# A change to a kernel

A Trainium2 kernel in raw Bass for eight cores. Each change is traced through the code before it is run; then its result is given, and at the end why.

## The inputs

From the reference program:

~~~python
kernel_name = 'mk_sandwich_d1_jaxref_1024_8283ee'
def setup_inputs(seed: int = 0):
    np.random.seed(seed)
    _w = jnp.asarray
    def _L0_attn_setup():
        import jax, jax.numpy as jnp
        import numpy as np
        D_MODEL = 1024
        N_HEADS = 16
        HEAD_DIM = 64
        WINDOW = 512
        ROPE_BASE = 10000.0
        def _rope_tables(L, hd, dtype):
            inv_freq = 1.0 / ROPE_BASE ** (jnp.arange(0, hd, 2, dtype=jnp.float32) / hd)
            freqs = jnp.arange(L, dtype=jnp.float32)[:, None] * inv_freq[None, :]
            cos = jnp.repeat(jnp.cos(freqs), 2, axis=-1).astype(dtype)
            sin = jnp.repeat(jnp.sin(freqs), 2, axis=-1).astype(dtype)
            return (cos, sin)
        def _rotate_half(x):
            x1 = x[..., ::2]
            x2 = x[..., 1::2]
            return jnp.stack((-x2, x1), axis=-1).reshape(x.shape)
        key = jax.random.key(seed)
        k1, k2, k3 = jax.random.split(key, 3)
        x = jax.random.normal(k1, (1, 4096, D_MODEL), jnp.float32)
        w_qkv = jax.random.normal(k2, (D_MODEL, 3 * D_MODEL), jnp.float32) * 0.02
        w_out = jax.random.normal(k3, (D_MODEL, D_MODEL), jnp.float32) * 0.02
        return {'x': x, 'w_qkv': w_qkv, 'w_out': w_out}
    _L0_attn_in = _L0_attn_setup()
    def _L0_ffn_setup():
        import jax, jax.numpy as jnp
        import numpy as np
        DIM = 1024
        def _reference_tuple_inner(x, W_r, W_k, W_v, mu_r, mu_k):
            B, T, C = x.shape
            x_prev = jnp.concatenate([jnp.zeros((B, 1, C), x.dtype), x[:, :-1, :]], axis=1)
            xr = mu_r * x + (1.0 - mu_r) * x_prev
            xk = mu_k * x + (1.0 - mu_k) * x_prev
            r = jax.nn.sigmoid(jnp.einsum('btc,dc->btd', xr, W_r))
            k = jnp.einsum('btc,dc->btd', xk, W_k)
            k_act = jnp.square(jax.nn.relu(k))
            out = r * jnp.einsum('btc,dc->btd', k_act, W_v)
            new_state = x[:, -1, :]
            return (out, new_state)
        key = jax.random.key(seed)
        ks = jax.random.split(key, 6)
        B, T, C = (8, 2048, DIM)
        x = jax.random.normal(ks[0], (B, T, C), dtype=jnp.float32)
        s = 1.0 / np.sqrt(C)
        W_r = jax.random.uniform(ks[1], (C, C), jnp.float32, -s, s)
        W_k = jax.random.uniform(ks[2], (C, C), jnp.float32, -s, s)
        W_v = jax.random.uniform(ks[3], (C, C), jnp.float32, -s, s)
        mu_r = jax.random.uniform(ks[4], (C,), jnp.float32)
        mu_k = jax.random.uniform(ks[5], (C,), jnp.float32)
        return {'x': x, 'W_r': W_r, 'W_k': W_k, 'W_v': W_v, 'mu_r': mu_r, 'mu_k': mu_k}
    _L0_ffn_in = _L0_ffn_setup()
    _d = {
        "L0_attn_x": _L0_attn_in["x"],
        "L0_attn_w_qkv": _L0_attn_in["w_qkv"],
        "L0_attn_w_out": _L0_attn_in["w_out"],
        "L0_ffn_W_r": _L0_ffn_in["W_r"],
        "L0_ffn_W_k": _L0_ffn_in["W_k"],
        "L0_ffn_W_v": _L0_ffn_in["W_v"],
        "L0_ffn_mu_r": _L0_ffn_in["mu_r"],
        "L0_ffn_mu_k": _L0_ffn_in["mu_k"],
    }
    _x0 = _d["L0_attn_x"]
    _d["L0_attn_x"] = jax.random.normal(jax.random.fold_in(jax.random.key(seed), 1), (4, 4096, 1024), dtype=_x0.dtype)
    del _x0
    return _d
~~~

## The kernel

This version passes the check below. Parts that the changes do not touch are left out, as marked.

~~~python
import numpy as np
import ml_dtypes
import concourse.bass as bass
import concourse.mybir as mybir
from concourse.bass_utils import run_bass_kernel_spmd
from contextlib import ExitStack
F32 = mybir.dt.float32
BF16 = mybir.dt.bfloat16
AF = mybir.ActivationFunctionType
ALU = mybir.AluOpType
AX = mybir.AxisListType
bfloat16 = ml_dtypes.bfloat16
D = 1024
NH = 16
HD = 64
EXT = 2560
NT = 20
QT0 = 3
NQ = NT - QT0
OUT_T = 2048
MASKV = -1e30
EPS = 1e-5
R = 6
XR = 5
RV = 6
PR = 4
TS = 16
SEMS = (
# ... lines 29 to 31 left out
    "mv1", "rstd1", "xln", "mm", "free0", "free1", "free2", "free3", "free4", "free5", "free6", "free7", "nat",
    "sc", "mx", "ex", "pt0", "pt1", "pt2", "pt3", "av", "oev",
    "mv2", "rstd2", "nb2", "t1n", "x2",
    "ld0", "ld1", "ld2", "ld3", "ld4", "mix0", "res0", "res1", "res2", "res3", "res4", "res5", "mv3", "rstd3", "xl2", "dif", "mix", "relu", "sig", "mv4", "rstd4", "nb4", "t2", "ob", "obv", "nbv", "store0", "store1", "store2", "store3", "store4", "store5",
)
MM_SLOT = {"x": -2, "k0": 1, "k1": 2, "q0": 3, "kt": 5, "q1": 6, "v0": 8, "qt": 9, "v1": 11, "ot": 40,
           "w0": 44, "w1": 47}
STEP_SLOT = {"xload": -17, "tabload": -21, "stats1": -8, "rstd1": -7, "norm1": -6, "stats2a": 46,
             "stats2b": 48, "rstd2": 48, "nb2": 49, "apply2": 51, "add2": 52, "spill": 54}
HEAD_SLOT = {
# ... lines 42 to 52 left out
KG = 27
QG = 37
V0_SLOT = {"0": 59, "1": 60, "2": 62, "3": 64}
S_OFF = 12
EX_LAG = 2
PT_LAG = 3
AV_LAG = 9
OEV_LAG = 10
# ... lines 61 to 64 left out
UNITS = [("fk", 0), ("fk", 1), ("fk", 2), ("fk", 3), ("fk", 4), ("fk", 5), ("fk", 6), ("fk", 7), ("fr", 0), ("fr", 1),
         ("fr", 2), ("fr", 3), ("fv", 0), ("fv", 1), ("fr", 4), ("fr", 5), ("fv", 2), ("fv", 3), ("fr", 6),
         ("fr", 7), ("fv", 4), ("fv", 5), ("fv", 6), ("fv", 7)]
EARLY_SLOT = {"stats3": 54, "rstd3": 56, "norm3": 58, "tx": 60}
MASK_OFF = 7
ITEM0 = {1: 320, 2: 345, 3: 369}
ITEM_STEP = {1: 3, 2: 2, 3: 3}
ITEM_SLOT = {"ld": -6, "stats3": -1, "rstd3": -1, "norm3": 1, "tx": 3}
MIX_START = {1: 337, 2: 358, 3: 382}
MIX_STEP = {1: 3, 2: 3, 3: 3}
DIF0 = 182
DIF_STEP = 16
POOL_STEP = 3
DIF_LEAD = 3
OUT_LAG = {"ff": 2, "rstd4": 2, "nb4": 3, "t2": 3, "ob": 5, "store": 12, "res": 0}
WF_SLOT = {"wfk": 305, "wfr": 316, "wfv": 327}
WF_STEP = 2
CAST0 = 80
CAST_STEP = 8
FULL_SLOT = 334
SPLIT = 640
HEAD_END = 59
N_FIRST = -30
def slot_table():
    table = {}
# ... lines 90 to 107 left out
        sup, o = divmod(i - 1, 4)
        for what, off in ITEM_SLOT.items():
            table[(what, ITEM0[sup] + ITEM_STEP[sup] * o + off)] = i
    for c in range(8):
        for sup in range(1, 4):
            n = MIX_START[sup] + MIX_STEP[sup] * c // 2
            table[("mix", n)] = 8 * sup + c
            table[("dif", n - DIF_LEAD)] = 8 * sup + c
        table[("dif", DIF0 + DIF_STEP * c)] = c
        for step in range(4):
            table[("pmix", DIF0 + DIF_STEP * c + POOL_STEP * (step + 1))] = 4 * c + step
    for sup in range(4):
# ... lines 120 to 138 left out
AT = slot_table()
N_LAST = max(max(n for what, n in AT), TS * (NT - 1) + S_OFF + 15 + max(AV_LAG, OEV_LAG)) + 1
def tile_at(n, what):
    return AT.get((what, n))
HEAD_USES = {}
MM_ORDER = ("x", "k0", "k1", "q0", "kt", "q1", "vc", "v0", "qt", "v1", "ot", "w0", "w1", "tx", "fk", "fr", "fv")
def mm_units():
    table, uses, open_uses, count = {}, {}, {}, 0
# ... lines 147 to 172 left out
MMI = mm_units()
def rope_units():
    table = {}
    for n in range(N_FIRST, N_LAST):
        for i, kind in enumerate(("k0", "k1", "q0", "q1")):
            t = tile_at(n, kind)
            if t is not None:
                table[(t, i)] = len(table)
    return table
ROPE = rope_units()
def mm_no(kind, t):
    return MMI[(kind, t)][0] + 1
def pair_no(t, p):
    return (t - QT0) * 8 + p
def head_at(n, lag):
    t, h = divmod(n - lag - S_OFF, TS)
    return (t, h) if QT0 <= t < NT else None
def head_no(t, h):
    return (t - QT0) * 16 + h
def group_no(t, g):
    return (t - QT0) * 2 + g
def rope_no(t, i):
    return ROPE[(t, i)]
def build_nc():
    nc = bass.Bass("TRN2", target_bir_lowering=False)
    d_x = nc.dram_tensor("x_ext", [EXT, D], F32, kind="ExternalInput").ap()
    d_wqkv = nc.dram_tensor("wqkv", [D, 3 * D], F32, kind="ExternalInput").ap()
    d_wout = nc.dram_tensor("wout", [D, D], F32, kind="ExternalInput").ap()
    d_wr = nc.dram_tensor("wr", [D, D], F32, kind="ExternalInput").ap()
    d_wk = nc.dram_tensor("wk", [D, D], F32, kind="ExternalInput").ap()
    d_wv = nc.dram_tensor("wv", [D, D], F32, kind="ExternalInput").ap()
    d_tabs = nc.dram_tensor("tabs", [128, EXT], F32, kind="ExternalInput").ap()
    d_mus = nc.dram_tensor("mus", [128, 16], F32, kind="ExternalInput").ap()
    d_consts = nc.dram_tensor("consts", [128, 8], F32, kind="ExternalInput").ap()
    d_ident = nc.dram_tensor("ident", [128, 128], BF16, kind="ExternalInput").ap()
    d_mq = nc.dram_tensor("mq", [128, 5 * 640], BF16, kind="ExternalInput").ap()
    d_out = nc.dram_tensor("out", [OUT_T, D], F32, kind="ExternalOutput").ap()
    d_wff = nc.dram_tensor("wff", [3, D, D], BF16, kind="Internal").ap()
    d_spill = nc.dram_tensor("x2spill", [NQ * 128, D], F32, kind="Internal").ap()
    es = ExitStack()
    S = {n: es.enter_context(nc.semaphore(n)) for n in SEMS}
# ... lines 214 to 220 left out
    with es:
        consts = es.enter_context(nc.sbuf_tensor("sb_consts", [128, 8], F32))
        mus = es.enter_context(nc.sbuf_tensor("sb_mus", [128, 16], F32))
        ident = es.enter_context(nc.sbuf_tensor("sb_ident", [128, 128], BF16))
        wbig = es.enter_context(nc.sbuf_tensor("wbig", [128, 24 * 1024], BF16))
        CE = consts[:, 2:3]
        CH = consts[:, 3:4]
        def wslice(base, c, lo, n):
            return wbig[:, base * 8192 + c * 1024 + lo:base * 8192 + c * 1024 + lo + n]
        with ExitStack() as p1:
            def sb(name, shape, dt):
                return p1.enter_context(nc.sbuf_tensor(name, shape, dt))
# ... lines 233 to 241 left out
            x2T = sb("x2T", [128, 2 * 8 * 520], BF16)
# ... lines 243 to 246 left out
            PT = sb("PT", [128, PR * 1280], BF16)
# ... lines 248 to 254 left out
            st1 = sb("st1", [128, 32], F32)
            st2 = sb("st2", [128, 32], F32)
            st3 = sb("st3", [128, 32], F32)
            st4 = sb("st4", [128, 32], F32)
            PS = p1.enter_context(nc.psum_tensor("PS", [128, 4096], F32))
# ... lines 260 to 272 left out
            xr_half = (xr0[:, 0:4096], PT[:, 0:4096])
            x2_home = (0, 0, 4160, 0)
            mixf = xl2a.ap().bitcast(F32)
            ffb = sneg[:, 0:2048]
            kTf = kT.ap().bitcast(F32)
            rb = qEO.ap().bitcast(F32)
            vf = v_nat.ap().bitcast(F32)
            def mm_col(kind, t):
                return MMI[(kind, t)][1] * 512
            def empty_sem(kind, t):
                return S["free%d" % MMI[(kind, t)][1]]
            def empty_cnt(kind, t):
                return MMI[(kind, t)][2] + 1
            def wait_bank(pe, kind, t):
                bank, uses = MMI[(kind, t)][1:]
                if uses > 0:
                    pe.wait_ge(S["free%d" % bank], uses)
                if bank < 4 and uses == HEAD_USES.get(bank, 0):
                    pe.wait_ge(S["mx"], NQ * 16)
            def wait_head(pe, bank):
                if HEAD_USES.get(bank, 0) > 0:
                    pe.wait_ge(S["free%d" % bank], HEAD_USES[bank])
            def xsem(t):
                return S[("x0", "x1", "x2r", "x3", "x4")[t % XR]]
            def ptsem(pr):
                return S["pt%d" % (pr % PR)]
            def tabsem(t):
                return S["tab%d" % (t % 4)]
            def spsem(t):
                return S["spA"] if t % 2 == 0 else S["spB"]
            def odd_even_cnt(t, first):
                return 16 * ((t - first) // 2 + 1)
            def x_tile(t):
                return xb[:, (t % XR) * 1024:(t % XR) * 1024 + 1024]
            def xlt_part(t, lo, n):
                if t < 2:
                    return t1h[:, t * 1024 + lo:t * 1024 + lo + n]
                if t < 4:
                    return (onat if t == 2 else oTs)[:, lo:lo + n]
                return xlt[:, (t % 2) * 1024 + lo:(t % 2) * 1024 + lo + n]
            def stat(tab, t, k, n):
                return tab[:, (t % 2) * 16 + k:(t % 2) * 16 + k + n]
# ... lines 315 to 328 left out
            def x2_tile(i):
                if i < 5:
                    return x_tile(i + QT0)
                if i < 9:
                    home = (tmpAB, tmpAB, xb, xb)[i - 5]
                    j = (i - 5) % 2
                else:
                    j = (i - 9) % 3 - 1
                    home = xb if j < 0 else tmpAB
                    j = 2 if j < 0 else j
                return home[:, j * 1024:(j + 1) * 1024]
            def xl2_part(i, lo, n):
                if i < 5:
                    return xl2a[:, lo:lo + n]
                return kqnat[:, (i % 2) * 1024 + lo:(i % 2) * 1024 + lo + n]
            def res_tile(g):
                return (kTf if g % 6 < 3 else vf)[:, (g % 3) * 1024:(g % 3) * 1024 + 1024]
            def stat2(tab, i, k, n):
                return tab[:, (i % 2) * 16 + k:(i % 2) * 16 + k + n]
            def spilled(eng, i):
                eng.wait_ge(spsem(i + QT0), odd_even_cnt(i + QT0, QT0))
            def sync_program(sync):
                for dst, src in ((consts, d_consts), (ident, d_ident), (mus, d_mus)):
                    sync.dma_start(out=dst[:], in_=src).then_inc(S["setup"], 16)
                for n in range(N_FIRST, N_LAST):
# ... lines 354 to 421 left out
                    g = tile_at(n, "res")
# ... lines 423 to 433 left out
                    if g is not None:
                        if g == 15:
                            sync.wait_ge(S["obv"], 1)
                            sync.dma_start(out=d_out[g * 128:(g + 1) * 128, 0:SPLIT],
                                           in_=res_tile(g)[:, 0:SPLIT]).then_inc(S["store3"], 16)
                        lo = SPLIT if g == 15 else 0
                        sync.wait_ge(S["ob"], g + 1)
                        sync.dma_start(out=d_out[g * 128:(g + 1) * 128, lo:1024], in_=res_tile(g)[:, lo:1024]).then_inc(
                            S["store%d" % (g % 6)], 16)
                for g in range(10, 16):
                    sync.wait_ge(S["store%d" % (g % 6)], 16 * (g // 6 + 1) + (16 if g == 15 else 0))
            def transposes(pe, kind, t, src, base):
                col = 2 * mm_col(kind, t)
                for c in range(8):
                    last = pe.transpose(PSb[:, col + c * 128:col + (c + 1) * 128],
                                        src[:, base + c * 128:base + (c + 1) * 128], ident[:])
                last.then_inc(S["mm"], 1)
            def product(pe, kind, t, base, lo):
                col = mm_col(kind, t)
                for c in range(8):
                    last = pe.matmul(PSf[:, col:col + 512], xlt_part(t, c * 128, 128),
                                     wslice(base, c, lo, 512), start=(c == 0), stop=(c == 7))
                last.then_inc(S["mm"], 1)
            def inputs(pe, t):
                wait_bank(pe, "x", t)
                pe.wait_ge(S["xln"], t + 1)
                transposes(pe, "x", t, xln, (t % 2) * 1024)
            def partial(pe, kind, t, base, lo, cc):
                col = mm_col(kind, t)
                for c in (2 * cc, 2 * cc + 1):
                    last = pe.matmul(PSf[:, col:col + 512], xlt_part(t, c * 128, 128),
                                     wslice(base, c, lo, 512), start=(c == 0), stop=(c == 7))
                if cc == 3:
                    last.then_inc(S["mm"], 1)
            def head_keys(pe):
                for cc in range(4):
                    pe.wait_ge(S["wk%d" % cc], 16)
                    for t in range(3):
                        if cc == 0:
                            wait_bank(pe, "k0", t)
                            wait_bank(pe, "k1", t)
                            pe.wait_ge(empty_sem("x", t), empty_cnt("x", t))
                        partial(pe, "k0", t, 1, 0, cc)
                        partial(pe, "k1", t, 1, 512, cc)
                    if cc == 1:
                        inputs(pe, 3)
            def head_queries(pe):
                for cc in range(4):
                    pe.wait_ge(S["wq%d" % cc], 16)
                    if cc == 0:
                        wait_bank(pe, "q0", QT0)
                        wait_bank(pe, "q1", QT0)
                    partial(pe, "q0", QT0, 0, 0, cc)
                    partial(pe, "q1", QT0, 0, 512, cc)
            def head_values(pe, cc):
                pe.wait_ge(S["wv%d" % cc], 16)
                if cc == 0:
                    wait_bank(pe, "v0", 0)
                    wait_bank(pe, "v1", 0)
                partial(pe, "v0", 0, 2, 0, cc)
                partial(pe, "v1", 0, 2, 512, cc)
# ... lines 495 to 498 left out
                    pe.wait_ge(empty_sem("qt", t), empty_cnt("qt", t))
# ... lines 500 to 532 left out
            def tensor_program(pe):
                pe.wait_ge(S["setup"], 48)
                for n in range(N_FIRST, N_LAST):
# ... lines 536 to 562 left out
                    t = tile_at(n, "q1")
# ... lines 564 to 573 left out
                    t = tile_at(n, "qt")
# ... lines 575 to 608 left out
                    i = tile_at(n, "tx")
# ... lines 610 to 618 left out
                    if u is not None:
# ... lines 620 to 622 left out
                        if u == 0:
                            pe.wait_ge(S["mix0"], 32)
                        elif j == 0:
                            pe.wait_ge(S["mix"], sup)
                        wait_bank(pe, "fk", u)
                        col = mm_col("fk", u)
                        for c in range(8):
                            last = pe.matmul(PSf[:, col:col + 512], wslice(1, c, j * 128, 128),
                                             xk_home[sup][:, c * 512:c * 512 + 512], start=(c == 0), stop=(c == 7))
                        last.then_inc(S["mm"], 1)
                    u = tile_at(n, "fr")
                    if u is not None:
                        sup, j = divmod(u, 8)
                        o, h = divmod(j, 2)
                        if u == 0:
                            pe.wait_ge(S["wfr"], 64)
                        wait_bank(pe, "fr", u)
                        col = mm_col("fr", u)
                        for c in range(8):
                            last = pe.matmul(PSf[:, col:col + 512],
# ... lines 643 to 691 left out
            def stats3(ve, i):
                if i < 5:
                    ve.wait_ge(S["x2"], i + 1)
                else:
                    ve.wait_ge(S["ld%d" % ((i - 5) % 5)], 16 * ((i - 5) // 5 + 1))
                ve.bn_stats(stat2(st3, i, 0, 6), x2_tile(i)[:, 0:512])
                ve.bn_stats(stat2(st3, i, 6, 6), x2_tile(i)[:, 512:1024])
                ve.drain()
                ve.bn_aggr(stat2(st3, i, 12, 2), stat2(st3, i, 0, 12)).then_inc(S["mv3"], 1)
            def norm3(ve, i):
                ve.wait_ge(S["rstd3"], i + 1)
                if 1 <= i < 5:
                    ve.wait_ge(S["mm"], mm_no("tx", i - 1))
                elif i >= 7:
                    ve.wait_ge(S["mm"], mm_no("tx", i - 2))
                elif i >= 5:
                    ve.wait_ge(S["mm"], mm_no("qt", NT - 1))
                ve.tensor_scalar(xl2_part(i, 0, 1024), x2_tile(i), stat2(st3, i, 12, 1),
                                 stat2(st3, i, 14, 1), ALU.subtract, ALU.mult).then_inc(S["xl2"], 1)
            def mix_chunk(ve, u):
                sup, c = divmod(u, 8)
                cur = x2_home[sup]
                if c == 0:
                    ve.wait_ge(empty_sem("tx", 4 + 4 * sup), empty_cnt("tx", 4 + 4 * sup))
                    if sup == 1:
                        ve.wait_ge(S["av"], NQ * 8)
                        for pr in range(NQ * 8 - PR, NQ * 8):
                            ve.wait_ge(ptsem(pr), 16 * (pr // PR + 1))
                    if sup >= 2:
                        ve.wait_ge(S["mm"], mm_no("fr", (sup - 2) * 8 + 7))
                d = xr_half[sup % 2][:, c * 512:(c + 1) * 512]
                xp = bass.AP(x2T, cur + c * 520 + 7, [[8320, 128], [1, 512]])
                ve.wait_ge(S["dif"], u + 1)
                ve.scalar_tensor_tensor(xk_home[sup][:, c * 512:(c + 1) * 512], d, mus[:, 8 + c:9 + c], xp,
                                        ALU.mult, ALU.add)
                last = ve.scalar_tensor_tensor(d, d, mus[:, c:c + 1], xp, ALU.mult, ALU.add)
                if c == 7:
                    last.then_inc(S["mix"], 1)
            def difference(gp, u):
                sup, c = divmod(u, 8)
                cur = x2_home[sup]
                if c == 0:
                    gp.wait_ge(empty_sem("tx", 4 + 4 * sup), empty_cnt("tx", 4 + 4 * sup))
                    if sup == 1:
                        gp.wait_ge(S["av"], NQ * 8)
                    if sup >= 2:
                        gp.wait_ge(S["mm"], mm_no("fr", (sup - 2) * 8 + 7))
                        gp.tensor_copy(bass.AP(x2T, cur + 7, [[8320, 128], [520, 8], [1, 1]]),
                                       bass.AP(x2T, x2_home[sup - 1] + 519, [[8320, 128], [520, 8], [1, 1]]))
                        gp.drain()
                gp.tensor_tensor(xr_half[sup % 2][:, c * 512:(c + 1) * 512],
                                 bass.AP(x2T, cur + c * 520 + 8, [[8320, 128], [1, 512]]),
                                 bass.AP(x2T, cur + c * 520 + 7, [[8320, 128], [1, 512]]),
                                 ALU.subtract).then_inc(S["dif"], 1)
            def pool_mix(gp, v):
                c, step = divmod(v, 4)
                d = xr_half[0][:, c * 512:(c + 1) * 512]
                xp = bass.AP(x2T, c * 520 + 7, [[8320, 128], [1, 512]])
                if step == 0:
                    gp.wait_ge(S["dif"], c + 1)
                    if c == 0:
                        gp.wait_ge(S["mm"], mm_no("tx", 4))
                if v > 0:
                    gp.wait_ge(S["mix0"], v)
                if step == 0:
                    gp.tensor_scalar(mixf[:], d, mus[:, 8 + c:9 + c], 1.0, ALU.mult, ALU.mult).then_inc(S["mix0"], 1)
                elif step == 1:
                    gp.tensor_tensor(xk_home[0][:, c * 512:(c + 1) * 512], mixf[:], xp,
                                     ALU.add).then_inc(S["mix0"], 1)
                elif step == 2:
                    gp.tensor_scalar(mixf[:], d, mus[:, c:c + 1], 1.0, ALU.mult, ALU.mult).then_inc(S["mix0"], 1)
                else:
                    gp.tensor_tensor(d, mixf[:], xp, ALU.add).then_inc(S["mix0"], 1)
                    if c == 7:
                        gp.wait_ge(S["mix0"], 32)
                        gp.tensor_copy(bass.AP(x2T, 7, [[8320, 128], [520, 8], [1, 1]]),
                                       bass.AP(x2T, 519, [[8320, 128], [520, 8], [1, 1]])).then_inc(S["mix0"], 1)
            def ff_out(ve, u):
                g, h = divmod(u, 2)
                col = mm_col("fv", u)
                ve.wait_ge(S["mm"], mm_no("fv", u))
                ve.wait_ge(S["sig"], u + 1)
                if u == 0:
                    ve.wait_ge(S["ex"], NQ * 16)
                if h == 0 and g >= 2:
                    ve.wait_ge(S["ob"], g - 1)
                fo = (g % 2) * 1024 + h * 512
                ve.tensor_tensor(ffb[:, fo:fo + 512], PSf[:, col:col + 512],
                                 rb[:, (u % 4) * 512:(u % 4) * 512 + 512], ALU.mult).then_inc(empty_sem("fv", u), 1)
                ve.drain()
                ve.bn_stats(stat2(st4, g, 6 * h, 6), ffb[:, fo:fo + 512])
                if h == 1:
                    ve.drain()
                    ve.bn_aggr(stat2(st4, g, 12, 2), stat2(st4, g, 0, 12)).then_inc(S["mv4"], 1)
            def vector_program(ve):
                for n in range(N_FIRST, N_LAST):
# ... lines 788 to 831 left out
                    if t is not None:
                        ve.wait_ge(empty_sem("w1", t), empty_cnt("w1", t))
                        ve.bn_stats(stat(st2, t, 6, 6), t1[:, 512:1024])
                        ve.drain()
                        ve.bn_aggr(stat(st2, t, 12, 2), stat(st2, t, 0, 12)).then_inc(S["mv2"], 1)
                    i = tile_at(n, "norm3")
                    if i is not None:
                        norm3(ve, i)
                    i = tile_at(n, "stats3")
                    if i is not None:
# ... lines 842 to 845 left out
                    g = tile_at(n, "nb4")
                    if g == 15:
# ... lines 848 to 851 left out
                        ve.tensor_scalar(left, left, stat2(st4, g, 12, 1), stat2(st4, g, 14, 1),
                                         ALU.subtract, ALU.mult)
                        ve.wait_ge(S["res3"], 16 * (g // 6 + 1))
                        ve.drain()
                        ve.tensor_tensor(res_tile(g)[:, 0:SPLIT], res_tile(g)[:, 0:SPLIT], left,
                                         ALU.add).then_inc(S["obv"], 1)
                    u = tile_at(n, "mix")
                    if u is not None:
                        mix_chunk(ve, u)
            def rstd_of(sc, tab, t, done):
                sc.activation(stat(tab, t, 14, 1), stat(tab, t, 13, 1), AF.Ln, bias=CE, scale=1.0)
                sc.drain()
                sc.activation(stat(tab, t, 14, 1), stat(tab, t, 14, 1), AF.Exp, bias=0.0, scale=CH).then_inc(S[done], 1)
# ... lines 865 to 880 left out
            def x2T_out(sc, i):
                col = 2 * mm_col("tx", i)
                sc.wait_ge(S["mm"], mm_no("tx", i))
                src = PSb[:, col:col + 1024].rearrange("p (c f) -> p c f", c=8)
                if i == 0:
                    dst = bass.AP(x2T, 7, [[8320, 128], [520, 8], [1, 1]])
                    src = src[:, :, 127:128]
                else:
                    sup, o = divmod(i - 1, 4)
                    if o == 0 and sup == 1:
                        sc.wait_ge(S["mix0"], 33)
                    if o == 0 and sup == 2:
                        sc.wait_ge(S["mm"], mm_no("fk", 7))
                    if o == 0 and sup == 3:
                        sc.wait_ge(S["mix"], 1)
                        sc.wait_ge(S["dif"], 17)
                    dst = bass.AP(x2T, x2_home[sup] + 8 + o * 128, [[8320, 128], [520, 8], [1, 128]])
                sc.activation(dst, src, AF.Copy).then_inc(empty_sem("tx", i), 1)
            def kact_out(sc, u):
                sup, j = divmod(u, 8)
                col = mm_col("fk", u)
                sc.wait_ge(S["mm"], mm_no("fk", u))
                sc.activation(PSf[:, col:col + 512], PSf[:, col:col + 512], AF.Relu).then_inc(S["relu"], 1)
                sc.wait_ge(S["relu"], u + 1)
                if sup > 0 and j == 0:
                    sc.wait_ge(S["mm"], mm_no("fv", sup * 8 - 1))
                sc.activation(kaT[:, j * 512:(j + 1) * 512], PSf[:, col:col + 512],
                              AF.Square).then_inc(empty_sem("fk", u), 1)
            def sig_out(sc, u):
                col = mm_col("fr", u)
                r = rb[:, (u % 4) * 512:(u % 4) * 512 + 512]
                sc.wait_ge(S["mm"], mm_no("fr", u))
                if u == 0:
                    sc.wait_ge(S["mx"], NQ * 16)
                if u >= 4:
                    sc.wait_ge(empty_sem("fv", u - 4), empty_cnt("fv", u - 4))
                sc.activation(r, PSf[:, col:col + 512], AF.Exp, bias=0.0, scale=-1.0).then_inc(empty_sem("fr", u), 1)
                sc.drain()
                sc.activation(r, r, AF.Ln, bias=1.0, scale=1.0)
                sc.drain()
                sc.activation(r, r, AF.Exp, bias=0.0, scale=-1.0).then_inc(S["sig"], 1)
            def scalar_program(sc):
                sc.wait_ge(S["setup"], 48)
                for n in range(N_FIRST, N_LAST):
# ... lines 925 to 950 left out
                    t = tile_at(n, "qt")
# ... lines 952 to 957 left out
                                      AF.Copy).then_inc(empty_sem("qt", t), 1)
# ... lines 959 to 963 left out
                    for h, kind in enumerate(("w0", "w1")):
                        t = tile_at(n, kind)
                        if t is not None:
                            col = mm_col(kind, t)
                            sc.wait_ge(S["mm"], mm_no(kind, t))
                            if t > QT0 and h == 0:
                                sc.wait_ge(S["x2"], t - QT0)
                            sc.activation(t1[:, h * 512:h * 512 + 512], PSf[:, col:col + 512],
                                          AF.Copy).then_inc(empty_sem(kind, t), 1)
                    u = tile_at(n, "fk")
                    if u is not None:
                        kact_out(sc, u)
                    u = tile_at(n, "fr")
                    if u is not None:
                        sig_out(sc, u)
                    i = tile_at(n, "tx")
                    if i is not None:
                        x2T_out(sc, i)
                    t = tile_at(n, "rstd1")
                    if t is not None:
                        sc.wait_ge(S["mv1"], t + 1)
                        rstd_of(sc, st1, t, "rstd1")
                    t = tile_at(n, "rstd2")
                    if t is not None:
                        sc.wait_ge(S["mv2"], t - QT0 + 1)
                        rstd_of(sc, st2, t, "rstd2")
                    t = tile_at(n, "apply2")
                    if t is not None:
                        sc.wait_ge(S["nb2"], t - QT0 + 1)
                        sc.activation(t1[:], t1[:], AF.Identity, bias=stat(st2, t, 15, 1),
                                      scale=stat(st2, t, 14, 1)).then_inc(S["t1n"], 1)
                    i = tile_at(n, "rstd3")
                    if i is not None:
                        sc.wait_ge(S["mv3"], i + 1)
                        rstd_of(sc, st3, i, "rstd3")
                    g = tile_at(n, "rstd4")
                    if g is not None:
                        sc.wait_ge(S["mv4"], g + 1)
                        rstd_of(sc, st4, g, "rstd4")
                    g = tile_at(n, "t2")
                    if g is not None:
                        fo = (g % 2) * 1024 + (SPLIT if g == 15 else 0)
                        end = (g % 2) * 1024 + 1024
                        if g == 15:
                            sc.wait_ge(S["nbv"], 1)
                        else:
                            sc.wait_ge(S["nb4"], g + 1)
                        sc.activation(ffb[:, fo:end], ffb[:, fo:end], AF.Identity,
                                      bias=stat2(st4, g, 15, 1), scale=stat2(st4, g, 14, 1)).then_inc(S["t2"], 1)
            def weight_load(gp, dst, src, sem, chunks=True):
                for c in range(4):
                    gp.dma_start(out=dst[:, 2 * c:2 * c + 2, :], in_=src[:, 2 * c:2 * c + 2, :]).then_inc(
                        S[sem + str(c) if chunks else sem], 16)
            def gpsimd_program(gp):
# ... lines 1018 to 1026 left out
                for n in range(N_FIRST, N_LAST):
                    for i, kind in ((0, "k0"), (1, "k1"), (2, "q0"), (3, "q1")):
                        t = tile_at(n, kind)
                        if t is not None:
# ... lines 1031 to 1034 left out
                            if i == 0 and t > 1:
                                gp.wait_ge(S["mm"], mm_no("kt", 0 if t == 2 else t - 1))
                            if i == 2:
                                gp.wait_ge(S["mm"], mm_no("qt", t - 1) if t > QT0 else mm_no("kt", 1))
                            gp.tensor_tensor(dst[:, (i % 2) * 512:(i % 2) * 512 + 512], tmpA[:, toff:toff + 512],
                                             tmpB[:, toff:toff + 512], ALU.add).then_inc(S["nat"], 1)
                    t = tile_at(n, "nb2")
                    if t is not None:
                        gp.wait_ge(S["rstd2"], t - QT0 + 1)
                        gp.tensor_scalar(stat(st2, t, 15, 1), stat(st2, t, 12, 1), stat(st2, t, 14, 1), -1.0,
                                         ALU.mult, ALU.mult).then_inc(S["nb2"], 1)
                    u = tile_at(n, "dif")
                    if u is not None:
                        difference(gp, u)
                    v = tile_at(n, "pmix")
                    if v is not None:
                        pool_mix(gp, v)
                    t = tile_at(n, "add2")
                    if t is not None:
                        gp.wait_ge(S["t1n"], t - QT0 + 1)
                        gp.tensor_tensor(x_tile(t), x_tile(t), t1[:], ALU.add).then_inc(S["x2"], 1)
                    i = tile_at(n, "cast")
# ... lines 1057 to 1059 left out
                                     in_=(d_wk, d_wr, d_wv)[m][r * 128:(r + 1) * 128, :]).then_inc(
                            S[("castk", "castr", "castv")[m]], 16)
                    g = tile_at(n, "nb4")
                    if g is not None and g < 15:
                        gp.wait_ge(S["rstd4"], g + 1)
                        gp.tensor_scalar(stat2(st4, g, 15, 1), stat2(st4, g, 12, 1), stat2(st4, g, 14, 1), -1.0,
                                         ALU.mult, ALU.mult).then_inc(S["nb4"], 1)
                    g = tile_at(n, "ob")
                    if g is not None:
                        lo = SPLIT if g == 15 else 0
                        fo = (g % 2) * 1024
                        gp.wait_ge(S["t2"], g + 1)
                        gp.wait_ge(S["res%d" % (g % 6)], 16 * (g // 6 + 1))
                        gp.tensor_tensor(res_tile(g)[:, lo:1024], res_tile(g)[:, lo:1024], ffb[:, fo + lo:fo + 1024],
                                         ALU.add).then_inc(S["ob"], 1)
            with nc.Block() as block:
                block.sync(sync_program)
                block.tensor(tensor_program)
# ... lines 1078 to 1101 left out
    mus = np.zeros((128, 16), np.float32)
# ... lines 1103 to 1106 left out
def _consts_for(half):
    consts = np.zeros((128, 8), np.float32)
    consts[:, 2] = EPS
    consts[:, 3] = -0.5
    return consts
def _tabs_for(pos):
    p = np.maximum(pos, 0).astype(np.float64)
    inv_freq = 1.0 / 10000.0 ** (np.arange(0, HD, 2, dtype=np.float64) / HD)
    fr = p[:, None] * inv_freq[None, :]
    cos = np.cos(fr)
    sin = np.sin(fr)
    t = np.zeros((EXT, 128), np.float32)
    t[:, 0:32] = cos
    t[:, 32:64] = cos
    t[:, 64:96] = -sin
    t[:, 96:128] = sin
    return t
def _tabs_sbufmajor(t):
    out = np.zeros((128, EXT), np.float32)
    for j in range(NT):
        out[:, j * 128:(j + 1) * 128] = t[j * 128:(j + 1) * 128, :]
    return out
def _mq_for(half):
    ii = np.arange(128)
    first = np.where(ii[None, :] >= ii[:, None] + 1, 0.0, MASKV).astype(np.float32)
    diag = np.where(ii[None, :] <= ii[:, None], 0.0, MASKV).astype(np.float32)
    out = np.zeros((128, 5, 640), np.float32)
    out[:, :, 0:128] = first[:, None, :]
    out[:, :, 512:640] = diag[:, None, :]
    if half == 0:
        for q in range(4):
            out[:, q, 0:(4 - q) * 128] = MASKV
    return out.reshape(128, 5 * 640).astype(bfloat16)
# ... lines 1140 to 1168 left out
    res = run_bass_kernel_spmd(nc, in_maps, core_ids=list(range(8)))
# ... lines 1170 to 1175 left out
~~~

## The check

Each version is built for the chip and then run in the instruction-level simulator with its race detector on. The run must end, and the outputs must be finite and agree with the reference within bounds. A version can fail by a data race, a semaphore race, a deadlock, NaN or inf, wrong values, a read of memory that it has not written, or a refusal by the build. The simulator fills memory that was never written with NaN and refuses most reads of bytes that still belong to an earlier tile.

## Change 1, to the kernel above

~~~diff
--- before.py
+++ after.py
@@ -32,7 +32,7 @@
     "mv1", "rstd1", "xln", "mm", "free0", "free1", "free2", "free3", "free4", "free5", "free6", "free7", "nat",
     "sc", "mx", "ex", "pt0", "pt1", "pt2", "pt3", "av", "oev",
     "mv2", "rstd2", "nb2", "t1n", "x2",
-    "ld0", "ld1", "ld2", "ld3", "ld4", "mix0", "res0", "res1", "res2", "res3", "res4", "res5", "mv3", "rstd3", "xl2", "dif", "mix", "relu", "sig", "mv4", "rstd4", "nb4", "t2", "ob", "obv", "nbv", "store0", "store1", "store2", "store3", "store4", "store5",
+    "ld0", "ld1", "ld2", "ld3", "ld4", "mix0", "res0", "res1", "res2", "res3", "res4", "res5", "mv3", "rstd3", "nb3", "mixr", "mud", "xl2", "dif", "mix", "relu", "mv4", "rstd4", "nb4", "t2", "ob", "obv", "nbv", "store0", "store1", "store2", "store3", "store4", "store5",
 )
 MM_SLOT = {"x": -2, "k0": 1, "k1": 2, "q0": 3, "kt": 5, "q1": 6, "v0": 8, "qt": 9, "v1": 11, "ot": 40,
            "w0": 44, "w1": 47}
@@ -76,6 +76,8 @@
 DIF_STEP = 16
 POOL_STEP = 3
 DIF_LEAD = 3
+RMIX_LAG = 3
+SMIX_LAG = 1
 OUT_LAG = {"ff": 2, "rstd4": 2, "nb4": 3, "t2": 3, "ob": 5, "store": 12, "res": 0}
 WF_SLOT = {"wfk": 305, "wfr": 316, "wfv": 327}
 WF_STEP = 2
@@ -113,6 +115,8 @@
             n = MIX_START[sup] + MIX_STEP[sup] * c // 2
             table[("mix", n)] = 8 * sup + c
             table[("dif", n - DIF_LEAD)] = 8 * sup + c
+            table[("rmix", n + RMIX_LAG)] = 8 * sup + c
+            table[("smix", n + SMIX_LAG)] = 8 * sup + c
         table[("dif", DIF0 + DIF_STEP * c)] = c
         for step in range(4):
             table[("pmix", DIF0 + DIF_STEP * c + POOL_STEP * (step + 1))] = 4 * c + step
@@ -273,6 +277,7 @@
             xr_half = (xr0[:, 0:4096], PT[:, 0:4096])
             x2_home = (0, 0, 4160, 0)
             mixf = xl2a.ap().bitcast(F32)
+            mixfs = (mixf, tabs)
             ffb = sneg[:, 0:2048]
             kTf = kT.ap().bitcast(F32)
             rb = qEO.ap().bitcast(F32)
@@ -623,7 +628,7 @@
                         if u == 0:
                             pe.wait_ge(S["mix0"], 32)
                         elif j == 0:
-                            pe.wait_ge(S["mix"], sup)
+                            pe.wait_ge(S["mix"], 8 * sup)
                         wait_bank(pe, "fk", u)
                         col = mm_col("fk", u)
                         for c in range(8):
@@ -636,6 +641,8 @@
                         o, h = divmod(j, 2)
                         if u == 0:
                             pe.wait_ge(S["wfr"], 64)
+                        elif j == 0:
+                            pe.wait_ge(S["mixr"], 8 * sup)
                         wait_bank(pe, "fr", u)
                         col = mm_col("fr", u)
                         for c in range(8):
@@ -694,18 +701,16 @@
                     ve.wait_ge(S["x2"], i + 1)
                 else:
                     ve.wait_ge(S["ld%d" % ((i - 5) % 5)], 16 * ((i - 5) // 5 + 1))
+                if i >= 7:
+                    ve.wait_ge(S["nb3"], i - 6)
                 ve.bn_stats(stat2(st3, i, 0, 6), x2_tile(i)[:, 0:512])
                 ve.bn_stats(stat2(st3, i, 6, 6), x2_tile(i)[:, 512:1024])
                 ve.drain()
                 ve.bn_aggr(stat2(st3, i, 12, 2), stat2(st3, i, 0, 12)).then_inc(S["mv3"], 1)
             def norm3(ve, i):
                 ve.wait_ge(S["rstd3"], i + 1)
-                if 1 <= i < 5:
+                if i >= 1:
                     ve.wait_ge(S["mm"], mm_no("tx", i - 1))
-                elif i >= 7:
-                    ve.wait_ge(S["mm"], mm_no("tx", i - 2))
-                elif i >= 5:
-                    ve.wait_ge(S["mm"], mm_no("qt", NT - 1))
                 ve.tensor_scalar(xl2_part(i, 0, 1024), x2_tile(i), stat2(st3, i, 12, 1),
                                  stat2(st3, i, 14, 1), ALU.subtract, ALU.mult).then_inc(S["xl2"], 1)
             def mix_chunk(ve, u):
@@ -723,10 +728,24 @@
                 xp = bass.AP(x2T, cur + c * 520 + 7, [[8320, 128], [1, 512]])
                 ve.wait_ge(S["dif"], u + 1)
                 ve.scalar_tensor_tensor(xk_home[sup][:, c * 512:(c + 1) * 512], d, mus[:, 8 + c:9 + c], xp,
-                                        ALU.mult, ALU.add)
-                last = ve.scalar_tensor_tensor(d, d, mus[:, c:c + 1], xp, ALU.mult, ALU.add)
-                if c == 7:
-                    last.then_inc(S["mix"], 1)
+                                        ALU.mult, ALU.add).then_inc(S["mix"], 1)
+            def mix_receptance(gp, u):
+                sup, c = divmod(u, 8)
+                d = xr_half[sup % 2][:, c * 512:(c + 1) * 512]
+                xp = bass.AP(x2T, x2_home[sup] + c * 520 + 7, [[8320, 128], [1, 512]])
+                gp.wait_ge(S["mud"], u - 7)
+                gp.wait_ge(S["mix"], u - 7)
+                gp.tensor_tensor(d, mixfs[u % 2][:, 0:512], xp, ALU.add).then_inc(S["mixr"], 1)
+            def scaled_difference(sc, u):
+                sup, c = divmod(u, 8)
+                if u == 8:
+                    sc.wait_ge(S["mix0"], 32)
+                    sc.wait_ge(empty_sem("q1", NT - 1), empty_cnt("q1", NT - 1))
+                sc.wait_ge(S["dif"], u + 1)
+                if u >= 10:
+                    sc.wait_ge(S["mixr"], u - 9)
+                sc.activation(mixfs[u % 2][:, 0:512], xr_half[sup % 2][:, c * 512:(c + 1) * 512], AF.Copy,
+                              scale=mus[:, c:c + 1]).then_inc(S["mud"], 1)
             def difference(gp, u):
                 sup, c = divmod(u, 8)
                 cur = x2_home[sup]
@@ -766,11 +785,18 @@
                         gp.wait_ge(S["mix0"], 32)
                         gp.tensor_copy(bass.AP(x2T, 7, [[8320, 128], [520, 8], [1, 1]]),
                                        bass.AP(x2T, 519, [[8320, 128], [520, 8], [1, 1]])).then_inc(S["mix0"], 1)
+            def outputs(eng, g):
+                lo = SPLIT if g == 15 else 0
+                fo = (g % 2) * 1024
+                eng.wait_ge(S["t2"], g + 1)
+                eng.wait_ge(S["res%d" % (g % 6)], 16 * (g // 6 + 1))
+                eng.tensor_tensor(res_tile(g)[:, lo:1024], res_tile(g)[:, lo:1024], ffb[:, fo + lo:fo + 1024],
+                                  ALU.add).then_inc(S["ob"], 1)
             def ff_out(ve, u):
                 g, h = divmod(u, 2)
                 col = mm_col("fv", u)
                 ve.wait_ge(S["mm"], mm_no("fv", u))
-                ve.wait_ge(S["sig"], u + 1)
+                ve.wait_ge(empty_sem("fr", u), empty_cnt("fr", u))
                 if u == 0:
                     ve.wait_ge(S["ex"], NQ * 16)
                 if h == 0 and g >= 2:
@@ -835,7 +861,7 @@
                         ve.drain()
                         ve.bn_aggr(stat(st2, t, 12, 2), stat(st2, t, 0, 12)).then_inc(S["mv2"], 1)
                     i = tile_at(n, "norm3")
-                    if i is not None:
+                    if i is not None and i < 5:
                         norm3(ve, i)
                     i = tile_at(n, "stats3")
                     if i is not None:
@@ -855,6 +881,9 @@
                         ve.drain()
                         ve.tensor_tensor(res_tile(g)[:, 0:SPLIT], res_tile(g)[:, 0:SPLIT], left,
                                          ALU.add).then_inc(S["obv"], 1)
+                    g = tile_at(n, "ob")
+                    if g is not None and g < 15:
+                        outputs(ve, g)
                     u = tile_at(n, "mix")
                     if u is not None:
                         mix_chunk(ve, u)
@@ -892,7 +921,7 @@
                     if o == 0 and sup == 2:
                         sc.wait_ge(S["mm"], mm_no("fk", 7))
                     if o == 0 and sup == 3:
-                        sc.wait_ge(S["mix"], 1)
+                        sc.wait_ge(S["mixr"], 8)
                         sc.wait_ge(S["dif"], 17)
                     dst = bass.AP(x2T, x2_home[sup] + 8 + o * 128, [[8320, 128], [520, 8], [1, 128]])
                 sc.activation(dst, src, AF.Copy).then_inc(empty_sem("tx", i), 1)
@@ -914,11 +943,7 @@
                     sc.wait_ge(S["mx"], NQ * 16)
                 if u >= 4:
                     sc.wait_ge(empty_sem("fv", u - 4), empty_cnt("fv", u - 4))
-                sc.activation(r, PSf[:, col:col + 512], AF.Exp, bias=0.0, scale=-1.0).then_inc(empty_sem("fr", u), 1)
-                sc.drain()
-                sc.activation(r, r, AF.Ln, bias=1.0, scale=1.0)
-                sc.drain()
-                sc.activation(r, r, AF.Exp, bias=0.0, scale=-1.0).then_inc(S["sig"], 1)
+                sc.activation(r, PSf[:, col:col + 512], AF.Sigmoid).then_inc(empty_sem("fr", u), 1)
             def scalar_program(sc):
                 sc.wait_ge(S["setup"], 48)
                 for n in range(N_FIRST, N_LAST):
@@ -970,6 +995,9 @@
                                 sc.wait_ge(S["x2"], t - QT0)
                             sc.activation(t1[:, h * 512:h * 512 + 512], PSf[:, col:col + 512],
                                           AF.Copy).then_inc(empty_sem(kind, t), 1)
+                    u = tile_at(n, "smix")
+                    if u is not None:
+                        scaled_difference(sc, u)
                     u = tile_at(n, "fk")
                     if u is not None:
                         kact_out(sc, u)
@@ -979,27 +1007,21 @@
                     i = tile_at(n, "tx")
                     if i is not None:
                         x2T_out(sc, i)
+                    i = tile_at(n, "norm3")
+                    if i is not None and i >= 5:
+                        sc.wait_ge(S["nb3"], i - 4)
+                        sc.wait_ge(S["mm"], mm_no("tx", i - 2) if i >= 7 else mm_no("qt", NT - 1))
+                        sc.activation(xl2_part(i, 0, 1024), x2_tile(i), AF.Identity, bias=stat2(st3, i, 15, 1),
+                                      scale=stat2(st3, i, 14, 1)).then_inc(S["xl2"], 1)
                     t = tile_at(n, "rstd1")
-                    if t is not None:
+                    if t is not None and t < 5:
                         sc.wait_ge(S["mv1"], t + 1)
                         rstd_of(sc, st1, t, "rstd1")
-                    t = tile_at(n, "rstd2")
-                    if t is not None:
-                        sc.wait_ge(S["mv2"], t - QT0 + 1)
-                        rstd_of(sc, st2, t, "rstd2")
                     t = tile_at(n, "apply2")
                     if t is not None:
                         sc.wait_ge(S["nb2"], t - QT0 + 1)
                         sc.activation(t1[:], t1[:], AF.Identity, bias=stat(st2, t, 15, 1),
                                       scale=stat(st2, t, 14, 1)).then_inc(S["t1n"], 1)
-                    i = tile_at(n, "rstd3")
-                    if i is not None:
-                        sc.wait_ge(S["mv3"], i + 1)
-                        rstd_of(sc, st3, i, "rstd3")
-                    g = tile_at(n, "rstd4")
-                    if g is not None:
-                        sc.wait_ge(S["mv4"], g + 1)
-                        rstd_of(sc, st4, g, "rstd4")
                     g = tile_at(n, "t2")
                     if g is not None:
                         fo = (g % 2) * 1024 + (SPLIT if g == 15 else 0)
@@ -1010,6 +1032,14 @@
                             sc.wait_ge(S["nb4"], g + 1)
                         sc.activation(ffb[:, fo:end], ffb[:, fo:end], AF.Identity,
                                       bias=stat2(st4, g, 15, 1), scale=stat2(st4, g, 14, 1)).then_inc(S["t2"], 1)
+            def rstd_pool(gp, tab, done):
+                gp.tensor_scalar(tab[:, 14:15], tab[:, 13:14], EPS, 1.0, ALU.add, ALU.mult)
+                gp.drain()
+                gp.tensor_tensor(tab[:, 14:15], tab[:, 14:15], CH, ALU.pow).then_inc(S[done], 1)
+            def scaled_mean(gp, tab, done):
+                gp.drain()
+                gp.tensor_scalar(tab[:, 15:16], tab[:, 12:13], tab[:, 14:15], -1.0, ALU.mult, ALU.mult).then_inc(
+                    S[done], 1)
             def weight_load(gp, dst, src, sem, chunks=True):
                 for c in range(4):
                     gp.dma_start(out=dst[:, 2 * c:2 * c + 2, :], in_=src[:, 2 * c:2 * c + 2, :]).then_inc(
@@ -1038,14 +1068,31 @@
                                 gp.wait_ge(S["mm"], mm_no("qt", t - 1) if t > QT0 else mm_no("kt", 1))
                             gp.tensor_tensor(dst[:, (i % 2) * 512:(i % 2) * 512 + 512], tmpA[:, toff:toff + 512],
                                              tmpB[:, toff:toff + 512], ALU.add).then_inc(S["nat"], 1)
+                    t = tile_at(n, "rstd1")
+                    if t is not None and t >= 5:
+                        gp.wait_ge(S["mv1"], t + 1)
+                        rstd_pool(gp, stat(st1, t, 0, 16), "rstd1")
                     t = tile_at(n, "nb2")
                     if t is not None:
-                        gp.wait_ge(S["rstd2"], t - QT0 + 1)
-                        gp.tensor_scalar(stat(st2, t, 15, 1), stat(st2, t, 12, 1), stat(st2, t, 14, 1), -1.0,
-                                         ALU.mult, ALU.mult).then_inc(S["nb2"], 1)
+                        gp.wait_ge(S["mv2"], t - QT0 + 1)
+                        if t >= QT0 + 2:
+                            gp.wait_ge(S["t1n"], t - QT0 - 1)
+                        rstd_pool(gp, stat(st2, t, 0, 16), "rstd2")
+                        scaled_mean(gp, stat(st2, t, 0, 16), "nb2")
+                    i = tile_at(n, "rstd3")
+                    if i is not None:
+                        gp.wait_ge(S["mv3"], i + 1)
+                        if i >= 2:
+                            gp.wait_ge(S["xl2"], i - 1)
+                        rstd_pool(gp, stat2(st3, i, 0, 16), "rstd3")
+                        if i >= 5:
+                            scaled_mean(gp, stat2(st3, i, 0, 16), "nb3")
                     u = tile_at(n, "dif")
                     if u is not None:
                         difference(gp, u)
+                    u = tile_at(n, "rmix")
+                    if u is not None:
+                        mix_receptance(gp, u)
                     v = tile_at(n, "pmix")
                     if v is not None:
                         pool_mix(gp, v)
@@ -1060,18 +1107,16 @@
                                      in_=(d_wk, d_wr, d_wv)[m][r * 128:(r + 1) * 128, :]).then_inc(
                             S[("castk", "castr", "castv")[m]], 16)
                     g = tile_at(n, "nb4")
-                    if g is not None and g < 15:
-                        gp.wait_ge(S["rstd4"], g + 1)
-                        gp.tensor_scalar(stat2(st4, g, 15, 1), stat2(st4, g, 12, 1), stat2(st4, g, 14, 1), -1.0,
-                                         ALU.mult, ALU.mult).then_inc(S["nb4"], 1)
+                    if g is not None:
+                        gp.wait_ge(S["mv4"], g + 1)
+                        if g >= 2:
+                            gp.wait_ge(S["t2"], g - 1)
+                        rstd_pool(gp, stat2(st4, g, 0, 16), "rstd4")
+                        if g < 15:
+                            scaled_mean(gp, stat2(st4, g, 0, 16), "nb4")
                     g = tile_at(n, "ob")
-                    if g is not None:
-                        lo = SPLIT if g == 15 else 0
-                        fo = (g % 2) * 1024
-                        gp.wait_ge(S["t2"], g + 1)
-                        gp.wait_ge(S["res%d" % (g % 6)], 16 * (g // 6 + 1))
-                        gp.tensor_tensor(res_tile(g)[:, lo:1024], res_tile(g)[:, lo:1024], ffb[:, fo + lo:fo + 1024],
-                                         ALU.add).then_inc(S["ob"], 1)
+                    if g == 15:
+                        outputs(gp, g)
             with nc.Block() as block:
                 block.sync(sync_program)
                 block.tensor(tensor_program)
~~~

### Trace

1. Inventory, in diff order.
- SEMS: `nb3`, `mixr`, `mud` added; `sig` removed.
- Slots: `rmix` at mix+3, `smix` at mix+1.
- `mixfs = (mixf, tabs)`.
- PE: `fk` waits `mix` 8*sup; `fr` waits `mixr` 8*sup.
- stats3: new `nb3` wait. norm3 stays on Vector for i<5 and goes to Scalar for i>=5.
- mix_chunk: one op, one `mix` per chunk. New mix_receptance (Pool) and scaled_difference (Scalar).
- `outputs`: Vector for g<15, Pool for g=15, all incrementing `ob`.
- ff_out waits `empty_sem("fr",u)`; sig_out is one Sigmoid.
- x2T_out for sup 3 waits `mixr` 8.
- rstd1 (t>=5), rstd2, rstd3 and rstd4 move to Pool through `rstd_pool` and `scaled_mean`.

2. Do the mix counts agree? Chunk 8 gives `mix`=1, `mud`=1, `mixr`=1; chunk 15 gives 8; chunk 31 gives 24. mix_receptance waits `mud`, `mix` >= u-7: 1, 8, 24. Both reads of `d` are then complete before Pool overwrites it. PE waits 8, 16, 24 on `mix` for fk and on `mixr` for fr. Counts agree.

3. Can the two scratch buffers be overwritten early? scaled_difference(10) waits `mixr` >= 1, which is chunk 8, the last reader of mixfs[0]. Chunk 11 waits for 2, chunk 9. For the first use, `mix0` >= 32 covers `mixf`, and q1's free count covers the last rope on `tabs`. The declaration of `tabs` is left out. Its four-way semaphores with 128-column tiles suggest 512 fp32 columns, but that is not visible. `mud` orders the writes before Pool reads them.

4. Slots of that loop: chunk 10 has mix at 337+3=340, smix at 341, rmix at 343. Its smix needs rmix(8), slot 340. Each wait points to an earlier slot, so this loop makes no cycle.

5. x2T reuse: sup 3 writes home 0, used by sup 1. `mixr` 8 implies `mix` 8, so the Vector and Pool reads are over; `dif` 17 follows the carry copy. Pool's carry copy for sup 3 then waits on empty tx(16). Ordered.

6. Does norm3 on Scalar see finished statistics? Item 5: Pool's nb3=1, Scalar waits i-4=1. Item 16: 12 and 12. stats3(7) waits `nb3` >= 1, item 5's last Pool read in that half. Pool's rstd3(7) waits `xl2` >= 6, so norm3(5) has read columns 14 and 15. `xl2` changes engine at item 5: Vector's norm3(4) precedes stats3(5), whose `mv3` leads through Pool to Scalar. The handover is ordered.

7. rstd1 changes engine at t=5. Under HEAD_SLOT norm1(4) is slot 33, and under STEP_SLOT stats1(5) is slot 72; norm1's own lines are left out, so its wait cannot be quoted. For rstd2, Pool waits `t1n` >= t-QT0-1, tile t-2's apply2. The drains separate each Pool column write from the next Pool read.

8. Is the arithmetic right? (var+1e-5)^(-0.5) with CH=-0.5 matches exp(-0.5*ln(var+eps)). The bias 15 is -mean*rstd, so Identity gives (x-mean)*rstd. Sigmoid replaces 1/(1+exp(-x)). The Trainium skill, in ScalarE: Activation LUTs, lists Sigmoid and says scale may be a per-partition pointer. The Trainium skill does not say whether Pool's tensor_tensor takes pow, or whether Copy accepts a pointer scale; a small chance of refusal remains. All Pool operands are SBUF.

9. Does ff_out still see r? The sole Sigmoid writes r and increments the fr bank, and `ve.wait_ge(empty_sem("fr", u), empty_cnt("fr", u))` follows it. Overwriting r at u>=4 waits fv(u-4). Closed by those two lines.

10. Can Pool's new work block on its earlier dif? Sup 3: dif(24) is slot 379 and needs tx(16), slot 369+9+3=381. rstd3(16) is 377, before the block, and Scalar's norm3(16) at 379 needs that. Scalar's t2 needs Pool's nb4 as before, in unchanged slots. No new cycle is visible.

11. Can Vector wait on itself through `ob`? ff_out(g, h=0) waits `ob` >= g-1, now made by Vector's own outputs(g-2). The unit placement is left out. Mix starts of 337, 358 and 382 for 24 units a sup point to about one unit a slot. Tightest in UNITS: fv3 at index 17 gives ob at 22; fv6 at 22 gives ff at 24. 22 precedes 24, so no self-wait on that reading.

12. Does `ob` keep a single order of increments? outputs(0..14) run on Vector, outputs(15) on Pool. Sync stores tile 14 after `sync.wait_ge(S["ob"], g + 1)`, that is 15. What orders Pool's increment for 15 after Vector's for 14? Pool's outputs(15) waits `t2` >= 16 and `res3` >= 48. t2(15) on Scalar waits `nbv` >= 1. Neither names `ob`.

13. So the question is whether Vector makes `nbv` after outputs(14). In the last sup, fv29 (closing g=14) is index 21 and fv31 (g=15) index 23. With the lags, ob(14) is 21+5=26 and nb4(15) is 23+3=26: the same slot at one unit per slot. Inside a slot Vector runs `if g == 15:` under `nb4` first and `outputs(ve, g)` after it. The line that raises `nbv` is left out; Vector's nb4 block is its natural place. Its sibling `obv` is raised there too, also before outputs(14).

14. Follow it: with `ob`=14, Vector raises `nbv`, then works through the left part, whose chain has a 640-column tensor_scalar, a wait, a drain and an add. Meanwhile Scalar does 384 columns of t2(15) and Pool adds 384 columns and raises `ob`. Vector may still have outputs(14), 1024 columns, to do. Pool's increment can make `ob` 15, and sync's wait for 15 is met by an increment that is not tile 14's. The store of tile 14 would then read res_tile(14) while Vector may be writing it. In the old code all `ob` increments were on Pool, in one queue.

15. Remaining: rstd4 for g=15 comes from Pool at count 16, and `t2` >= g-1 protects columns 14 and 15. ff_out's `ob` wait protects st4 on reuse. Neither orders step 12's two increments.

16. Weighing: the surviving fault is `ob`, raised by Vector for tile 14 and by Pool for tile 15 with no wait between them. A semaphore race on sync's `ob` >= 15 is the forecast, ranked above the data race it permits. The doubt lies in the hidden unit slots: a wider tail would put outputs(14) before `nbv` and close it. Operand legality is the smaller doubt.

Verdict before the run: it fails with a semaphore race (chance of passing: 32 in 100).

### Result

The version failed with a semaphore race.

~~~text
SemaphoreRace: SP (I-726) waits for semaphore $188 ob >= 15, which can be met by DVE (I-8393) (incremented it to 15) and also by Pool (I-10732) (incremented it to 16): on hardware the wait may pass after either.
~~~

## Trying a fix

Steps 12 to 14 found it: DVE's increment to 15 is `outputs(ve, 14)`, Pool's to 16 is `outputs(gp, 15)`, and SP waits for 15. The repair tried orders Pool's increment after all fifteen of Vector's; a Pool wait on `ob` before `outputs(gp, g)` does that.

~~~diff
--- before.py
+++ after.py
@@ -1117,4 +1117,5 @@
                     g = tile_at(n, "ob")
                     if g == 15:
+                        gp.wait_ge(S["ob"], 15)
                         outputs(gp, g)
             with nc.Block() as block:
~~~

Pool's increment now follows every increment that the wait for 15 counts, so it cannot replace tile 14's. Vector's `outputs(ve, 14)` needs `t2` 15 and `res2`, neither from Pool's last output, and Pool's `nb4` work comes before it, so no cycle appears. The handovers of `xl2` and `rstd1` look ordered. The remaining risk is a hidden fault, such as the extent or last use of `tabs`, or a left-out wait. Chance of passing: 80 in 100.

The patched version passed the check.

The run confirms that the added Pool wait removes the reported race and makes no deadlock; the patched version was not run on a chip. It cures the fault and keeps the change. It gives up the overlap of Pool's tile 15 add with Vector's tile 14 add. A Scalar wait for `ob` >= 15 before `t2` of tile 15 would likely also order them. The forecast's view of the `rstd1` handover rests partly on left-out lines.

## Why change 1 failed

For a wait for at least a count, an increment that the wait did not count is safe when it is ordered after the wait, or after all the increments that the wait counted. This is settled from the tools' source. Pool's one increment, for tile 15, had neither order relative to SP's wait for 15.

Before the change all the increments of `ob` stood on Pool, in tile order, so its own queue supplied that order.

On a chip, where engines are ordered only through semaphores (the Trainium skill, The Big Picture), the store of tile 14 could likely start before Vector's add has landed, unless the unprinted `nbv` increment follows that add. Not run.

The trace in hindsight. The forecast was right, by the right cause. Steps 12 to 14 decided it, and what they say of the missing order holds.

Steps 13 and 14 placed the `nbv` increment, and step 11 the units, on left-out lines; step 3 guessed the width of `tabs`, and step 7 left rstd1's earlier reader unquoted. The message confirms the missing order, though not the slots.

The pass of the patched version settles, for this check, the doubts of step 8 on pow in Pool's tensor_tensor and a pointer scale with Copy, as well as the loops of steps 4, 10 and 11, since it keeps those lines.

To carry over. When a change moves some of the increments of one counting semaphore to another engine, check at the handover that the new engine's first increment is ordered, directly or through other waits, after the old engine's last, or else after every wait whose count it could otherwise help to meet. With neither order, a waiter's count that can be met by either engine's increment no longer identifies its producer.
